# A change to a kernel

A Trainium2 kernel in Tile for eight cores. Each change is traced through the code before it is run; then its result is given, and at the end why.

## The inputs

From the reference program:

~~~python
kernel_name = 'mk_flamingo_gated_d1_seqx_r2_dc914b'
~~~

The reference program's inputs, by name, type and shape, before any split over the cores:

~~~text
x: bfloat16 [4, 2048, 512]
ctx_768: bfloat16 [4, 154, 384]
g_xattn: bfloat16 [1]
g_ffn: bfloat16 [1]
L0_xattn_Wq: bfloat16 [512, 1024]
L0_xattn_Wk: bfloat16 [384, 1024]
L0_xattn_Wv: bfloat16 [384, 1024]
L0_xattn_Wo: bfloat16 [1024, 512]
L0_xattn_bo: bfloat16 [512]
L0_ffn_router_w: bfloat16 [512, 8]
L0_ffn_w1: bfloat16 [8, 512, 2048]
L0_ffn_w2: bfloat16 [8, 2048, 512]
~~~

## The kernel

This version passes the check below.

~~~python
from contextlib import ExitStack
from concourse import mybir, bass
ALU = mybir.AluOpType
ACT = mybir.ActivationFunctionType
AX = mybir.AxisListType
ENG = mybir.EngineType
BF = mybir.dt.bfloat16
F32 = mybir.dt.float32
I32 = mybir.dt.int32
PSUM = bass.MemoryType.PSUM
NT = 8
D = 512
H = 16
KEYS = 154
REM = KEYS - 128
RW = 516
GROUPS = [list(range(8))]
REACH = 60.0
def input_shard_spec():
    eight = ("core_a", "core_b", "hbm")
    return {
        "x": (("core_a", "core_b"), "hbm", None),
        "ctx_768": (("core_a", "core_b"), None, None),
        "L0_ffn_w1": (eight, None, None),
        "L0_ffn_w2": (eight, None, None),
    }
def kernel(tc, ins, outs):
    with tc.manual_schedule():
        _body(tc, ins, outs)
def _body(tc, ins, outs):
    nc = tc.nc
    x = ins["x"][:].rearrange("b s d -> (b s) d")
    ctx = ins["ctx_768"][:].rearrange("b s d -> (b s) d")
    wq, wk, wv, wo = (ins["L0_xattn_W" + c][:] for c in "qkvo")
    bo = ins["L0_xattn_bo"][:]
    rw = ins["L0_ffn_router_w"][:]
    w1 = ins["L0_ffn_w1"][:].rearrange("e d f -> (e d) f")
    w2 = ins["L0_ffn_w2"][:].rearrange("e f d -> (e f) d")
    out = outs[0][:].rearrange("b s d -> (b s) d")
    ag = nc.dram_tensor("ag_rows", [NT * 8 * 128, RW], BF)
    agt = ag[:].rearrange("(t r p) d -> t p r d", t=NT, r=8)
    es = ExitStack()
    const = es.enter_context(tc.tile_pool(name="const", bufs=1))
    work = es.enter_context(tc.tile_pool(name="work", bufs=2))
    early_cm = tc.tile_pool(name="early", bufs=1)
    early = early_cm.__enter__()
    pick_in = const.tile([128, 8, NT], BF, name="pick_in")
    xt = early.tile([128, NT, D], BF, name="xt")
    ctx_s = early.tile([128, 2, 384], BF, name="ctx_s")
    wk_s = early.tile([128, 3, 1024], BF, name="wk_s")
    wq_s = early.tile([128, 4, 1024], BF, name="wq_s")
    wv_s = early.tile([128, 3, 1024], BF, name="wv_s")
    gx = early.tile([128, 2], BF, name="gx")
    bo_s = early.tile([128, D], BF, name="bo_s")
    rw_s = early.tile([128, 4, 8], BF, name="rw_s")
    wo_s = const.tile([128, 8, D], BF, name="wo_s")
    w1_s = const.tile([128, 4, 2048], BF, name="w1_s")
    w2_s = const.tile([128, 16, D], BF, name="w2_s")
    xv = x.rearrange("(t p) d -> p t d", p=128)
    wqv = wq.rearrange("(k p) n -> p k n", p=128)
    nc.scalar.preload_act_table_set("natural_log_exp_and_others")
    diff = early.tile([128, 128], BF, name="diff")
    nc.gpsimd.iota(diff[:], pattern=[[1, 128]], base=0, channel_multiplier=-1,
                   allow_small_or_imprecise_dtypes=True)
    nc.scalar.dma_start(out=ctx_s[0:REM, 1], in_=ctx[128:KEYS])
    nc.scalar.dma_start(out=ctx_s[:, 0], in_=ctx[0:128])
    nc.sync.dma_start(out=xt[:, 0:2], in_=xv[:, 0:2])
    nc.sync.dma_start(out=wk_s[:], in_=wk.rearrange("(k p) n -> p k n", p=128))
    nc.sync.dma_start(out=xt[:, 2:4], in_=xv[:, 2:4])
    nc.sync.dma_start(out=wq_s[:, :, 0:512], in_=wqv[:, :, 0:512])
    nc.sync.dma_start(out=wq_s[:, :, 512:1024], in_=wqv[:, :, 512:1024])
    nc.sync.dma_start(out=xt[:, 4:8], in_=xv[:, 4:8])
    nc.sync.dma_start(out=wv_s[:], in_=wv.rearrange("(k p) n -> p k n", p=128))
    nc.sync.dma_start(out=wo_s[:], in_=wo.rearrange("(k p) n -> p k n", p=128))
    nc.sync.dma_start(out=w1_s[:], in_=w1.rearrange("(k p) f -> p k f", p=128))
    nc.sync.dma_start(out=w2_s[:], in_=w2.rearrange("(k p) d -> p k d", p=128))
    eps = const.tile([128, 1], F32, name="eps")
    nc.gpsimd.memset(eps[:], 1e-5)
    ident = const.tile([128, 128], BF, name="ident")
    nc.vector.tensor_scalar(ident[:], diff[:], 0.0, None, ALU.is_equal)
    kr = const.tile([128, 8, 64], BF, name="kr")
    nc.gpsimd.memset(kr[:], 0.0)
    nc.gpsimd.dma_start(out=gx[:, 0:1], in_=ins["g_xattn"][:].rearrange("(o f) -> o f", o=1).to_broadcast([128, 1]))
    nc.gpsimd.dma_start(out=gx[:, 1:2], in_=ins["g_ffn"][:].rearrange("(o f) -> o f", o=1).to_broadcast([128, 1]))
    nc.gpsimd.dma_start(out=bo_s[:], in_=bo.rearrange("(o d) -> o d", o=1).to_broadcast([128, D]))
    nc.gpsimd.dma_start(out=rw_s[:], in_=rw.rearrange("(k p) e -> p k e", p=128))
    ones = const.tile([128, 128], BF, name="ones")
    nc.gpsimd.memset(ones[:], 1.0)
    vr = const.tile([128, 4, 4, 65], BF, name="vr")
    nc.gpsimd.memset(vr[:], 0.0)
    for j in range(4):
        nc.gpsimd.memset(vr[32 * j:32 * j + REM, :, j, 64:65], 1.0)
    vm = const.tile([128, H, 65], BF, name="vm")
    nc.gpsimd.memset(vm[:, :, 64:65], 1.0)
    halves = early.tile([128, 2], BF, name="halves")
    nc.gpsimd.memset(halves[:], 0.0)
    nc.gpsimd.memset(halves[0:64, 0:1], 1.0)
    nc.gpsimd.memset(halves[64:128, 1:2], 1.0)
    big = early.tile([128, 2], BF, name="big")
    nc.gpsimd.memset(big[:], 0.0)
    nmt = const.tile([128, NT * 128], BF, name="nmt")
    nc.gpsimd.memset(nmt[:], 0.0)
    bo_t = early.tile([128, D], F32, name="bo_t")
    ht = early.tile([128, 4, NT * 128], BF, name="ht")
    xb = const.tile([128, NT, D], F32, name="xb")
    qt = const.tile([128, 8, NT * 128], BF, name="qt")
    kt = const.tile([128, 8, KEYS], BF, name="kt")
    ctxt = early.tile([128, 3, KEYS], BF, name="ctxt")
    x1 = [const.tile([128, D], BF, name=f"x1_{t}") for t in range(NT)]
    auxb = const.tile([128, NT, 4], BF, name="auxb")
    pick = const.tile([128, NT], BF, name="pick")
    es1 = ExitStack()
    cc = es1.enter_context(tc.collective(replica_groups=GROUPS, shared_outs=[ag[:], pick_in[:]], sems=2))
    s_pick, s_row = cc.sems
    def rstd_of(mv, rstd, tag):
        n = mv.shape[1]
        ln = work.tile([128, n, 1], F32, name="ln", tag="ln" + tag)
        nc.scalar.activation(ln[:], mv[:, :, 1:2], ACT.Ln, bias=eps[:])
        nc.scalar.activation(rstd, ln[:], ACT.Exp, scale=-0.5)
    def moments(src, mv, tag):
        st = work.tile([128, 6], F32, name="st", tag="st" + tag, bufs=4)
        nc.vector.bn_stats(st[:], src)
        nc.vector.bn_aggr(mv, st[:])
    psa = ExitStack()
    ps1 = psa.enter_context(tc.tile_pool(name="ps_one", bufs=2, space=PSUM))
    pss = psa.enter_context(tc.tile_pool(name="ps_s", bufs=1, space=PSUM))
    pst = psa.enter_context(tc.tile_pool(name="ps_st", bufs=2, space=PSUM))
    mv1 = early.tile([128, NT, 2], F32, name="mv1")
    rs1 = early.tile([128, NT, 1], F32, name="rs1")
    hbs = {}
    def norm_stats(t0):
        for t in range(t0, t0 + 2):
            moments(xt[:, t], mv1[:, t], "a")
        rstd_of(mv1[:, t0:t0 + 2], rs1[:, t0:t0 + 2], "a")
    def norm_apply(t):
        hb = early.tile([128, D], BF, name="hb", bufs=4)
        nc.vector.tensor_scalar(hb[:], xt[:, t], mv1[:, t, 0:1], rs1[:, t], ALU.subtract, ALU.mult)
        hbs[t] = hb
    def norm_turn(t):
        tp = ps1.tile([128, 4, 128], BF, name="tp", tag="one")
        for k in range(4):
            nc.tensor.transpose(tp[:, k], hbs[t][:, k * 128:(k + 1) * 128], ident[:])
        nc.vector.tensor_copy(ht[:, :, t * 128:(t + 1) * 128], tp[:])
    def queries(ch, m, copy):
        qp = ps1.tile([128, D], F32, name="qp", tag="one")
        for k in range(4):
            nc.tensor.matmul(qp[:], lhsT=wq_s[:, k, m * 128:(m + 1) * 128],
                             rhs=ht[:, k, ch * 512:(ch + 1) * 512], start=(k == 0), stop=(k == 3))
        copy(qt[:, m, ch * 512:(ch + 1) * 512], qp[:])
    def keys(m0, n):
        kp = pst.tile([128, n, KEYS], F32, name="kp", tag="st")
        for m in range(m0, m0 + n):
            for k in range(3):
                nc.tensor.matmul(kp[:, m - m0], lhsT=wk_s[:, k, m * 128:(m + 1) * 128], rhs=ctxt[:, k],
                                 start=(k == 0), stop=(k == 2))
        nc.scalar.copy(kt[:, m0:m0 + n], kp[:])
        nc.gpsimd.tensor_copy(kr[0:64, m0:m0 + n, 0:REM], kt[0:64, m0:m0 + n, 128:KEYS])
        nc.gpsimd.tensor_copy(kr[64:128, m0:m0 + n, 32:32 + REM], kt[64:128, m0:m0 + n, 128:KEYS])
    def vals(c):
        vp = pst.tile([128, 2, D], F32, name="vp", tag="st")
        for k in range(3):
            nc.tensor.matmul(vp[:, 0], lhsT=ctxt[:, k, 0:128], rhs=wv_s[:, k, c * 512:(c + 1) * 512],
                             start=(k == 0), stop=(k == 2))
        for k in range(3):
            for j in range(4):
                nc.tensor.matmul(vp[32 * j:32 * j + REM, 1], lhsT=ctxt[:, k, 128:KEYS],
                                 rhs=wv_s[:, k, c * 512:(c + 1) * 512], start=(k == 0), stop=(k == 2),
                                 tile_position=(0, 32 * j))
        nc.scalar.copy(vm[:, 8 * c:8 * c + 8, 0:64], vp[:, 0].rearrange("p (h d) -> p h d", d=64))
        for j in range(4):
            nc.scalar.copy(
                vr[32 * j:32 * j + REM, 2 * c:2 * c + 2, j, 0:64],
                vp[32 * j:32 * j + REM, 1].rearrange("p (g j d) -> p g j d", g=2, j=4)[:, :, j])
    gram = pss.tile([128, 8, 64], F32, name="gram", tag="sp")
    gs = early.tile([128, 8, 64], BF, name="gs")
    ku = early.tile([128, 8, KEYS], BF, name="ku")
    def gram_of(m):
        for k in range(4):
            for b in range(2):
                w = wq_s[:, k, (2 * m + b) * 64:(2 * m + b + 1) * 64]
                nc.tensor.matmul(gram[64 * b:64 * b + 64, m], lhsT=w, rhs=w, start=(k == 0), stop=(k == 3))
    def gram_keys(m0, n):
        up = pst.tile([128, n, KEYS], F32, name="up", tag="st")
        for m in range(m0, m0 + n):
            for b in range(2):
                r = slice(64 * b, 64 * b + 64)
                nc.tensor.matmul(up[r, m - m0], lhsT=gs[r, m], rhs=kt[r, m], start=True, stop=True)
        nc.vector.tensor_tensor(ku[:, m0:m0 + n], up[:], kt[:, m0:m0 + n], ALU.mult)
    def lengths():
        sq = pst.tile([128, 2, 8, 2], F32, name="sq", tag="st")
        for m in range(8):
            nc.tensor.matmul(sq[:, 0, m], lhsT=ku[:, m, 0:128], rhs=halves[:], start=True, stop=True)
            nc.tensor.matmul(sq[0:REM, 1, m], lhsT=ku[:, m, 128:KEYS], rhs=halves[:], start=True, stop=True)
        nc.vector.tensor_reduce(big[:, 0:1], sq[:, 0].rearrange("p m b -> p (m b)"), AX.X, ALU.max)
        nc.vector.tensor_reduce(big[0:REM, 1:2], sq[0:REM, 1].rearrange("p m b -> p (m b)"), AX.X, ALU.max)
    wide = const.tile([1, 1], I32, name="wide")
    def compare():
        bt = pst.tile([1, 2, 128], BF, name="bt", tag="st")
        for i in range(2):
            nc.tensor.transpose(bt[:, i], big[:, i:i + 1], ident[:])
        top = early.tile([1, 1], F32, name="top")
        nc.vector.tensor_reduce(top[:], bt[:].rearrange("o i p -> o (i p)"), AX.X, ALU.max)
        nc.vector.tensor_single_scalar(wide[:], top[:], (REACH * 8.0) ** 2 / D, op=ALU.is_ge)
    norm_stats(0)
    for k in range(3):
        cp = ps1.tile([128, KEYS], BF, name="cp", tag="one")
        nc.tensor.transpose(cp[:, 0:128], ctx_s[:, 0, k * 128:(k + 1) * 128], ident[:])
        nc.tensor.transpose(cp[:, 128:KEYS], ctx_s[0:REM, 1, k * 128:(k + 1) * 128], ident[0:REM, 0:REM])
        nc.vector.tensor_copy(ctxt[:, k], cp[:])
    norm_apply(0)
    norm_apply(1)
    keys(0, 3)
    norm_turn(0)
    norm_turn(1)
    norm_stats(2)
    keys(3, 3)
    norm_apply(2)
    norm_apply(3)
    keys(6, 2)
    norm_turn(2)
    norm_turn(3)
    queries(0, 0, nc.scalar.copy)
    queries(0, 1, nc.scalar.copy)
    norm_stats(4)
    for m in range(4):
        gram_of(m)
    queries(0, 2, nc.scalar.copy)
    queries(0, 3, nc.scalar.copy)
    norm_apply(4)
    norm_apply(5)
    for m in range(4, 8):
        gram_of(m)
    nc.scalar.copy(gs[:], gram[:])
    queries(0, 4, nc.scalar.copy)
    norm_stats(6)
    queries(0, 5, nc.scalar.copy)
    gram_keys(0, 3)
    norm_turn(4)
    norm_apply(6)
    norm_apply(7)
    gram_keys(3, 3)
    queries(0, 6, nc.scalar.copy)
    gram_keys(6, 2)
    norm_turn(5)
    queries(0, 7, nc.scalar.copy)
    lengths()
    norm_turn(6)
    norm_turn(7)
    vals(0)
    compare()
    flag = nc.values_load(wide[:], engines=[ENG.PE, ENG.DVE], min_val=0, max_val=1)
    vals(1)
    sel_m = const.tile([128, 8, 128], BF, name="sel_m")
    nc.gpsimd.tensor_scalar(
        sel_m[0:64], ident[0:64, 0:16:2].unsqueeze(2).to_broadcast([64, 8, 128]), -1.0, None, ALU.mult)
    nc.gpsimd.tensor_scalar(
        sel_m[64:128], ident[64:128, 65:80:2].unsqueeze(2).to_broadcast([64, 8, 128]), -1.0, None, ALU.mult)
    sel_r = const.tile([128, 8, 2, 32], BF, name="sel_r")
    nc.gpsimd.memset(sel_r[:], 0.0)
    nc.gpsimd.tensor_scalar(
        sel_r[0:64, :, :, 0:REM],
        ident[0:64, 0:16].rearrange("p (a b) -> p a b", b=2).unsqueeze(3).to_broadcast([64, 8, 2, REM]),
        -1.0, None, ALU.mult)
    nm = const.tile([128, 128], BF, name="nm")
    def row_max(t):
        tsl = slice(t * 128, (t + 1) * 128)
        nc.vector.memset(nm[:], 0.0)
        for h0, n in ((0, 6), (6, 6), (12, 4)):
            sp = pst.tile([128, 2, 512], F32, name="sp", tag="st")
            for i in range(n):
                h = h0 + i
                b, j = i % 2, i // 2
                r = 64 * (h % 2)
                nc.tensor.matmul(sp[:, b, j * KEYS:(j + 1) * KEYS], lhsT=qt[r:r + 64, h // 2, tsl],
                                 rhs=kt[r:r + 64, h // 2], start=True, stop=True)
            nc.vector.tensor_reduce(
                nm[:, h0:h0 + n].rearrange("p (j b) -> p b j", b=2),
                sp[:, :, 0:(n // 2) * KEYS].rearrange("p b (j s) -> p b j s", s=KEYS),
                AX.X, ALU.max)
        nc.vector.tensor_copy(nm[:, 64:80], nm[:, 0:16])
        np_ = ps1.tile([128, 128], BF, name="np_", tag="one")
        nc.tensor.transpose(np_[:], nm[:], ident[:])
        nc.vector.tensor_copy(nmt[:, tsl], np_[:])
    def guard(ch):
        with tc.If(flag > 0):
            for t in range(4 * ch, 4 * ch + 4):
                row_max(t)
    pt = [[None] * 8, [None] * 8]
    pr = [[None] * 2, [None] * 2]
    pools = {}
    def probs(ch, j):
        csl = slice(ch * 512, (ch + 1) * 512)
        sp = pst.tile([128, 2, 512], F32, name="stp", tag="st")
        for b in range(2):
            r = 64 * b
            nc.tensor.matmul(sp[:, b], lhsT=kt[r:r + 64, j, 0:128], rhs=qt[r:r + 64, j, csl],
                             start=True, stop=False)
        for b in range(2):
            r = 64 * b
            nc.tensor.matmul(sp[:, b], lhsT=sel_m[r:r + 64, j], rhs=nmt[r:r + 64, csl],
                             start=False, stop=True)
        p = pools["att"].tile([128, 2, 512], BF, name="pt", bufs=16)
        nc.scalar.activation(p[:], sp[:], ACT.Exp, scale=0.125)
        pt[ch][j] = p
    def probs_rem(ch, gg):
        csl = slice(ch * 512, (ch + 1) * 512)
        sp = pst.tile([128, 2, 512], F32, name="srp", tag="st")
        for i in range(2):
            for b in range(2):
                pair = 2 * (2 * gg + i) + b
                nc.tensor.matmul(sp[64 * b:64 * b + 64, i], lhsT=kr[:, pair], rhs=qt[:, pair, csl],
                                 start=True, stop=False)
            for b in range(2):
                pair = 2 * (2 * gg + i) + b
                nc.tensor.matmul(sp[64 * b:64 * b + 64, i], lhsT=sel_r[:, pair].rearrange("p a b -> p (a b)"),
                                 rhs=nmt[:, csl], start=False, stop=True)
        p = pools["att"].tile([128, 2, 512], BF, name="pr", bufs=4)
        nc.scalar.activation(p[:], sp[:], ACT.Exp, scale=0.125)
        pr[ch][gg] = p
    o_sb, ots, x1ts, sts = {}, {}, {}, {}
    def values(t, pool, tag, g0):
        ch = t // 4
        lsl = slice((t % 4) * 128, (t % 4 + 1) * 128)
        if g0 == 0:
            o_sb[t] = pools["att"].tile([128, H, 64], BF, name="o_s", bufs=2)
        av = pool.tile([128, 2, 512], F32, name="av", tag=tag)
        for i in range(2):
            g = g0 + i
            nc.tensor.matmul(av[:, i, 0:260], lhsT=pr[ch][g // 2][:, g % 2, lsl],
                             rhs=vr[:, g].rearrange("p j d -> p (j d)"), start=True, stop=False,
                             skip_group_check=True)
            for jj in range(4):
                h = 4 * g + jj
                nc.tensor.matmul(av[:, i, jj * 65:(jj + 1) * 65], lhsT=pt[ch][h // 2][:, h % 2, lsl],
                                 rhs=vm[:, h], start=False, stop=(jj == 3), skip_group_check=True)
        avv = av[:, :, 0:260].rearrange("p i (j d) -> p i j d", d=65)
        rec = work.tile([128, 2, 4, 1], F32, name="rec")
        nc.vector.reciprocal(rec[:], avv[:, :, :, 64:65])
        nc.vector.tensor_tensor(
            o_sb[t][:, 4 * g0:4 * g0 + 8].rearrange("p (i j) d -> p i j d", i=2), avv[:, :, :, 0:64],
            rec[:].to_broadcast([128, 2, 4, 64]), ALU.mult)
    def turn(t, op_):
        for m in range(8):
            nc.tensor.transpose(op_[:, m], o_sb[t][:, 2 * m:2 * m + 2].rearrange("p h d -> p (h d)"), ident[:])
        ot = pools["att"].tile([128, 8, 128], BF, name="ot", bufs=2)
        nc.scalar.copy(ot[:], op_[:])
        ots[t] = ot
    def project(t):
        wp = ps1.tile([128, D], F32, name="wp", tag="one")
        for m in range(8):
            nc.tensor.matmul(wp[:], lhsT=ots[t][:, m], rhs=wo_s[:, m], start=(m == 0), stop=(m == 7))
        nc.vector.scalar_tensor_tensor(x1[t][:], wp[:], tg[:, 0:1], xb[:, t], ALU.mult, ALU.add)
        row_inc.append(cc.remote_dma_broadcast_einops(
            agt[t][:, :, 0:D], x1[t][:], remote_sem=s_row, repeat="R p f -> S p R f"))
        moments(x1[t][:], mv2[:, t], "b")
        if t % 2 == 1:
            rstd_of(mv2[:, t - 1:t + 1], aux[:, t - 1:t + 1, 2:3], "b")
    row_inc = []
    mv2 = const.tile([128, NT, 2], F32, name="mv2")
    aux = const.tile([128, NT, 4], F32, name="aux")
    lg = const.tile([128, NT, 8], F32, name="lg")
    nc.gpsimd.memset(auxb[:], 0.0)
    def turn_x1(t, xp):
        for k in range(4):
            nc.tensor.transpose(xp[:, k], x1[t][:, k * 128:(k + 1) * 128], ident[:])
        x1t = pools["att"].tile([128, 4, 128], BF, name="x1t", bufs=2)
        nc.scalar.copy(x1t[:], xp[:])
        x1ts[t] = x1t
    def route(t):
        lp = ps1.tile([128, 8], F32, name="lp", tag="one")
        for q in range(8):
            nc.tensor.matmul(lp[:], lhsT=x1ts[t][:, q % 4], rhs=rwh[:, q // 4, q % 4],
                             start=(q == 0), stop=(q == 7))
        nc.vector.tensor_scalar(lg[:, t], lp[:], aux[:, t, 2:3], None, ALU.mult)
    def choose(t0, n):
        ts = slice(t0, t0 + n)
        lm = work.tile([128, n, 1], F32, name="lm")
        nc.vector.tensor_reduce(lm[:], lg[:, ts], AX.X, ALU.max)
        ld = work.tile([128, n, 8], F32, name="ld")
        nc.vector.tensor_tensor(ld[:], lg[:, ts], lm[:].to_broadcast([128, n, 8]), ALU.subtract)
        eq = work.tile([128, n, 8], F32, name="eq")
        nc.vector.scalar_tensor_tensor(eq[:], ld[:], 0.0, erev[:, 0:n], ALU.is_ge, ALU.mult)
        nc.vector.tensor_reduce(pick[:, ts].unsqueeze(2), eq[:], AX.X, ALU.max)
        ex = work.tile([128, n, 8], F32, name="ex")
        nc.scalar.activation(ex[:], ld[:], ACT.Exp)
        inc = None
        if t0 + n == NT:
            nc.scalar.preload_act_table_set("gelu_apprx_tanh_and_others")
            inc = cc.remote_dma_broadcast_einops(
                pick_in[:], pick[:], remote_sem=s_pick, repeat="R p f -> S p R f")
        sm = work.tile([128, n, 1], F32, name="sm")
        nc.vector.tensor_reduce(sm[:], ex[:], AX.X, ALU.add)
        nc.vector.reciprocal(sm[:], sm[:])
        nc.vector.tensor_copy(auxb[:, ts, 1:2], mv2[:, ts, 0:1])
        nc.vector.tensor_copy(auxb[:, ts, 2:3], aux[:, ts, 2:3])
        nc.vector.tensor_scalar(auxb[:, ts, 0:1], sm[:], tg[:, 1:2], None, ALU.mult)
        for t in range(t0, t0 + n):
            row_inc.append(cc.remote_dma_broadcast_einops(
                agt[t][:, :, D:RW], auxb[:, t], remote_sem=s_row, repeat="R p f -> S p R f"))
        return inc
    guard(0)
    tg = const.tile([128, 2], F32, name="tg")
    att_cm = tc.tile_pool(name="att", bufs=2)
    pools["att"] = att_cm.__enter__()
    def small_consts():
        nc.vector.tensor_scalar(tg[:], gx[:], 30.0, None, ALU.min)
        nc.scalar.activation(tg[:], tg[:], ACT.Exp, scale=2.0)
        yield
        nc.vector.tensor_scalar(tg[:], tg[:], 1.0, None, ALU.add)
        nc.vector.reciprocal(tg[:], tg[:])
        nc.vector.tensor_scalar(tg[:], tg[:], -2.0, 1.0, ALU.mult, ALU.add)
        nc.vector.tensor_scalar(bo_t[:], bo_s[:], tg[:, 0:1], None, ALU.mult)
        for t in range(NT):
            nc.gpsimd.tensor_tensor(xb[:, t], xt[:, t], bo_t[:], ALU.add)
        yield
        rm = pss.tile([128, 8], F32, name="rm", tag="sp")
        for k in range(4):
            nc.tensor.matmul(rm[:], lhsT=ones[:], rhs=rw_s[:, k], start=(k == 0), stop=(k == 3))
        rmean = work.tile([128, 8], F32, name="rmean", bufs=1)
        nc.vector.tensor_scalar(rmean[:], rm[:], 1.0 / D, None, ALU.mult)
        rwc = work.tile([128, 4, 8], F32, name="rwc", bufs=1)
        nc.vector.tensor_tensor(rwc[:], rw_s[:], rmean[:].unsqueeze(1).to_broadcast([128, 4, 8]), ALU.subtract)
        nc.vector.tensor_copy(rwh[:, 0], rwc[:])
        nc.vector.tensor_tensor(rwh[:, 1], rwc[:], rwh[:, 0], ALU.subtract)
        yield
        nc.vector.tensor_scalar(uinc[:], diff[:], 0.0, None, ALU.is_ge)
        nc.vector.tensor_scalar(uexc[:], diff[:], 0.0, None, ALU.is_gt)
        yield
        nc.vector.tensor_scalar(sup[:], diff[:], 1.0, None, ALU.is_equal)
        nc.vector.tensor_tensor(step[:], ident[:], sup[:], ALU.subtract)
        yield
    rwh = const.tile([128, 2, 4, 8], BF, name="rwh")
    uinc = const.tile([128, 128], BF, name="uinc")
    uexc = const.tile([128, 128], BF, name="uexc")
    sup = const.tile([128, 128], BF, name="sup")
    step = const.tile([128, 128], BF, name="step")
    slot_f = const.tile([128, 1024], F32, name="slot_f")
    slot_b = const.tile([64, 256], BF, name="slot_b")
    slotp = const.tile([128, NT], F32, name="slotp")
    erev = const.tile([128, 4, 8], F32, name="erev")
    steps = small_consts()
    for j in range(0, 8, 2):
        queries(1, j, nc.vector.tensor_copy)
        queries(1, j + 1, nc.vector.tensor_copy)
        probs(0, j)
        next(steps, None)
        probs(0, j + 1)
        next(steps, None)
    nc.gpsimd.iota(slot_f[:], pattern=[[1, 1024]], base=0, channel_multiplier=0,
                   allow_small_or_imprecise_dtypes=True)
    nc.gpsimd.iota(slot_b[:], pattern=[[1, 256]], base=0, channel_multiplier=0,
                   allow_small_or_imprecise_dtypes=True)
    nc.gpsimd.iota(slotp[:], pattern=[[128, NT]], base=0, channel_multiplier=1,
                   allow_small_or_imprecise_dtypes=True)
    nc.gpsimd.iota(erev[:], pattern=[[0, 4], [-1, 8]], base=8, channel_multiplier=0,
                   allow_small_or_imprecise_dtypes=True)
    wcol = const.tile([128, 2], BF, name="wcol")
    ci = const.tile([128, 4], I32, name="ci")
    nc.gpsimd.iota(ci[:, 0:1], pattern=[[0, 1]], base=0, channel_multiplier=1)
    nc.vector.tensor_single_scalar(ci[:, 1:2], ci[:, 0:1], 63, op=ALU.bitwise_and)
    nc.vector.tensor_single_scalar(ci[:, 2:3], ci[:, 1:2], 3, op=ALU.arith_shift_right)
    nc.vector.tensor_single_scalar(ci[:, 3:4], ci[:, 0:1], 7, op=ALU.bitwise_and)
    cf = const.tile([128, 4], F32, name="cf")
    nc.vector.tensor_copy(cf[:], ci[:])
    nc.vector.tensor_copy(wcol[:, 0:1], cf[:, 1:2])
    nc.vector.tensor_scalar(wcol[:, 1:2], cf[:, 3:4], 8.0, cf[:, 2:3], ALU.mult, ALU.add)
    dw = pss.tile([128, 2], F32, name="dw", tag="sp")
    nc.tensor.matmul(dw[:], lhsT=step[:], rhs=wcol[:], start=True, stop=True)
    nc.vector.tensor_copy(wcol[:], dw[:])
    pid = nc.vector.partition_id()
    mine = const.tile([128, 1], F32, name="mine")
    nc.vector.tensor_copy(mine[:], erev[:, 0, bass.ds(pid, 1)])
    is_mine = const.tile([128, 8], F32, name="is_mine")
    nc.vector.tensor_scalar(is_mine[:], erev[:, 0], mine[:], None, ALU.is_equal)
    is_prior = const.tile([128, 8], F32, name="is_prior")
    nc.vector.tensor_scalar(is_prior[:], erev[:, 0], mine[:], None, ALU.is_gt)
    probs_rem(0, 0)
    guard(1)
    probs_rem(0, 1)
    def one(name, shape, dtype):
        return ps1.tile(shape, dtype, name=name, tag="one")
    for t in range(4):
        values(t, pss, "sp", 0)
        probs(1, 2 * t)
        probs(1, 2 * t + 1)
        if t >= 3:
            route(t - 3)
        values(t, pss, "sp", 2)
        if t >= 1:
            project(t - 1)
        turn(t, one("op_", [128, 8, 128], BF))
        if t >= 2:
            turn_x1(t - 2, one("xp", [128, 4, 128], BF))
    probs_rem(1, 0)
    probs_rem(1, 1)
    for t in range(4, NT):
        if t == 4:
            project(3)
        values(t, pst, "st", 0)
        values(t, pst, "st", 2)
        route(t - 3)
        if t > 4:
            project(t - 1)
        if t == 6:
            choose(0, 4)
        ox = pss.tile([128, 2, 512], F32, name="ox", tag="sp")
        turn(t, ox[:, 0].bitcast(BF).rearrange("p (m n) -> p m n", m=8))
        turn_x1(t - 2, ox[:, 1].bitcast(BF)[:, 0:512].rearrange("p (m n) -> p m n", m=4))
    ox = pst.tile([128, 2, 512], F32, name="ox2", tag="st")
    turn_x1(6, ox[:, 1].bitcast(BF)[:, 0:512].rearrange("p (m n) -> p m n", m=4))
    route(5)
    choose(4, 2)
    project(7)
    route(6)
    turn_x1(7, ox[:, 0].bitcast(BF)[:, 0:512].rearrange("p (m n) -> p m n", m=4))
    route(7)
    p_inc = choose(6, 2)
    psa.close()
    att_cm.__exit__(None, None, None)
    early_cm.__exit__(None, None, None)
    late = es.enter_context(tc.tile_pool(name="late", bufs=2))
    psf = es.enter_context(tc.tile_pool(name="ps_f", bufs=1, space=PSUM))
    def find(mk, cols, n, tag, slots, res):
        tot = psf.tile([cols, 1], F32, name="tot", tag="g", bufs=2)
        nc.tensor.matmul(tot[:], lhsT=mk, rhs=ones[:, 0:1], start=True, stop=True)
        tots = late.tile([cols, 1], BF, name="tots" + tag, bufs=1)
        nc.vector.tensor_copy(tots[:], tot[:])
        dmk = late.tile([128, cols], BF, name="dmk" + tag, bufs=1)
        nc.vector.tensor_tensor(dmk[:, 1:cols], mk[:, 1:cols], mk[:, 0:cols - 1], ALU.subtract)
        nc.vector.tensor_copy(dmk[:, 0:1], mk[:, 0:1])
        yield
        cps = psf.tile([cols, 2], F32, name="cps", tag="g", bufs=2)
        nc.tensor.matmul(cps[:, 0:1], lhsT=uexc[0:cols, 0:cols], rhs=tots[:], start=True, stop=True)
        nc.tensor.matmul(cps[:, 1:2], lhsT=sup[0:cols, 0:cols], rhs=tots[:], start=True, stop=True)
        wps = psf.tile([cols, 128], F32, name="wps", tag="g", bufs=2)
        nc.tensor.matmul(wps[:], lhsT=dmk[:], rhs=uinc[:], start=True, stop=True)
        col = late.tile([cols, 1], F32, name="col" + tag, bufs=1)
        nc.vector.tensor_copy(col[:], cps[:, 0:1])
        wsb = late.tile([cols, 131], BF, name="wsb" + tag, bufs=1)
        nc.vector.tensor_copy(wsb[:, 128:129], cps[:, 1:2])
        nc.vector.tensor_copy(wsb[:, 0:128], wps[:])
        nc.vector.tensor_copy(wsb[:, 129:131], wcol[0:cols])
        past = late.tile([cols, n * 128], BF, name="past" + tag, bufs=1)
        nc.vector.tensor_scalar(past[:], slots, col[:], None, ALU.is_ge)
        cnt = late.tile([128, n], F32, name="cnt" + tag, bufs=1)
        gidx = late.tile([128, n], I32, name="gidx" + tag, bufs=1)
        tidx = late.tile([128, n], I32, name="tidx" + tag, bufs=1)
        for a in range(0, n, 2):
            yield
            gps = psf.tile([128, 2, 256], F32, name="gps", tag="g", bufs=2)
            for u in range(2):
                nc.tensor.matmul(gps[:, u, 0:131], lhsT=past[:, (a + u) * 128:(a + u + 1) * 128], rhs=wsb[:],
                                 start=True, stop=True)
            sl = late.tile([128, 2, 1], F32, name="sl", bufs=2)
            nc.vector.tensor_tensor(sl[:], slotp[:, a:a + 2].unsqueeze(2), gps[:, :, 128:129], ALU.subtract)
            for u in range(2):
                junk = late.tile([128, 128], BF, name="junk")
                nc.vector.tensor_scalar(junk[:], gps[:, u, 0:128], sl[:, u], None, ALU.is_le, ALU.add,
                                        accum_out=cnt[:, a + u:a + u + 1])
            nc.vector.scalar_tensor_tensor(gidx[:, a:a + 2], gps[:, :, 130:131].rearrange("p a o -> p (a o)"),
                                           128.0, cnt[:, a:a + 2], ALU.mult, ALU.add)
            if tag == "b":
                nc.vector.scalar_tensor_tensor(
                    tidx[:, a:a + 2], gps[:, :, 129:130].rearrange("p a o -> p (a o)"),
                    128.0, cnt[:, a:a + 2], ALU.mult, ALU.add)
        res += [gidx, tidx]
    def fetch(rows, idx):
        nc.gpsimd.indirect_dma_start(
            out=rows, out_offset=None, in_=ag[:], in_offset=bass.IndirectOffsetOnAxis(ap=idx, axis=0))
    def place(rows, idx):
        ins_ = nc.gpsimd.indirect_dma_start(
            out=out, out_offset=bass.IndirectOffsetOnAxis(ap=idx, axis=0), in_=rows, in_offset=None)
        tc.declare_no_dep(ins_.ins, group="scatter", reason="tokens are distinct")
        tc.add_to_no_dep_group("scatter", ins_.ins)
    cc.wait_inc(s_pick, p_inc, acquire=[pick_in[:]])
    pk = pick_in[:].rearrange("p r t -> p (r t)")
    mk = late.tile([128, 128], BF, name="mk", bufs=1)
    nc.vector.tensor_scalar(mk[:, 0:64], pk, mine[:], None, ALU.is_equal)
    first_two = []
    for _ in find(mk[:, 0:64], 64, 2, "a", slot_b[:], first_two):
        pass
    xg = [late.tile([128, RW], BF, name=f"xg{a}", bufs=1) for a in range(NT)]
    res = [late.tile([128, RW], BF, name=f"res{a}", bufs=1) for a in range(2)]
    cc.wait_inc(s_row, sum(row_inc), acquire=[ag[:]])
    for a in range(2):
        fetch(xg[a][:], first_two[0][:, a:a + 1])
    es1.close()
    ridx = late.tile([128, 8, NT], I32, name="ridx", bufs=1)
    yall = [late.tile([128, 8, D], BF, name=f"yall{a}", bufs=1) for a in range(NT)]
    cc = es.enter_context(tc.collective(
        replica_groups=GROUPS, shared_outs=[ridx[:]] + [t[:] for t in yall], sems=9))
    s_idx, s_y = cc.sems[0], cc.sems[1:9]
    kept = late.tile([128, NT], F32, name="kept", bufs=1)
    i_inc = []
    def fill():
        ohx = late.tile([128, 64, 8], BF, name="ohx", bufs=1)
        nc.vector.tensor_tensor(ohx[:], pk.unsqueeze(2).to_broadcast([128, 64, 8]),
                                erev[:, 0].unsqueeze(1).to_broadcast([128, 64, 8]), ALU.is_equal)
        tot = psf.tile([64, 8], F32, name="tot", tag="g", bufs=2)
        for e in range(8):
            nc.tensor.matmul(tot[:, e:e + 1], lhsT=ohx[:, :, e], rhs=ones[:, 0:1], start=True, stop=True)
        tots = late.tile([64, 8], BF, name="tots", bufs=1)
        nc.vector.tensor_copy(tots[:], tot[:])
        before = late.tile([64, 64, 8], BF, name="before", bufs=1)
        nc.vector.tensor_tensor(before[:], uexc[0:64, 0:64].unsqueeze(2).to_broadcast([64, 64, 8]),
                                tots[:].unsqueeze(1).to_broadcast([64, 64, 8]), ALU.mult)
        yield
        num = psf.tile([128, 8], F32, name="num", tag="g", bufs=2)
        nc.tensor.matmul(num[:], lhsT=ones[0:64], rhs=tots[:], start=True, stop=True)
        free = late.tile([128, 8], F32, name="free", bufs=1)
        nc.vector.tensor_scalar(free[:], num[:], -1.0, 1024.0, ALU.mult, ALU.add)
        junk9 = late.tile([128, 8], F32, name="junk9")
        first = late.tile([128, 1], F32, name="first", bufs=1)
        nc.vector.scalar_tensor_tensor(junk9[:], free[:], 0.0, is_prior[:], ALU.max, ALU.mult, accum_out=first[:])
        last = late.tile([128, 1], F32, name="last", bufs=1)
        junk7 = late.tile([128, 8], F32, name="junk7")
        nc.vector.scalar_tensor_tensor(junk7[:], free[:], 0.0, is_mine[:], ALU.max, ALU.mult, accum_out=last[:])
        nc.vector.tensor_tensor(last[:], last[:], first[:], ALU.add)
        pos = psf.tile([128, 512], F32, name="pos", tag="g", bufs=2)
        nc.tensor.matmul(pos[:], lhsT=uinc[:], rhs=ohx[:].rearrange("p c e -> p (c e)"), start=True, stop=False)
        nc.tensor.matmul(pos[:], lhsT=ones[0:64], rhs=before[:].rearrange("p c e -> p (c e)"),
                         start=False, stop=True)
        over = late.tile([128, 64, 8], BF, name="over", bufs=1)
        nc.vector.scalar_tensor_tensor(over[:], pos[:].rearrange("p (c e) -> p c e", e=8), 1024.5, ohx[:],
                                       ALU.is_ge, ALU.mult)
        dm = late.tile([128, 64], BF, name="dm", bufs=1)
        nc.vector.tensor_reduce(dm[:], over[:], AX.X, ALU.max)
        yield
        dt = psf.tile([64, 1], F32, name="dt", tag="g", bufs=2)
        nc.tensor.matmul(dt[:], lhsT=dm[:], rhs=ones[:, 0:1], start=True, stop=True)
        dts = late.tile([64, 1], F32, name="dts", bufs=1)
        nc.vector.tensor_copy(dts[:], dt[:])
        db = late.tile([64, 64], BF, name="db", bufs=1)
        nc.vector.tensor_scalar(db[:], uexc[0:64, 0:64], dts[:], None, ALU.mult)
        yield
        rank = psf.tile([128, 64], F32, name="rank", tag="g", bufs=2)
        nc.tensor.matmul(rank[:], lhsT=uinc[:], rhs=dm[:], start=True, stop=False)
        nc.tensor.matmul(rank[:], lhsT=ones[0:64], rhs=db[:], start=False, stop=True)
        after = late.tile([128, 64], BF, name="after", bufs=1)
        nc.vector.scalar_tensor_tensor(after[:], rank[:], first[:], dm[:], ALU.is_gt, ALU.mult)
        nc.vector.scalar_tensor_tensor(mk[:, 64:128], rank[:], last[:], after[:], ALU.is_le, ALU.mult)
        junk8 = late.tile([128, 8], F32, name="junk8")
        n_mine = late.tile([128, 1], F32, name="n_mine", bufs=1)
        nc.vector.scalar_tensor_tensor(junk8[:], num[:], 0.0, is_mine[:], ALU.add, ALU.mult, accum_out=n_mine[:])
        nc.vector.tensor_scalar(kept[:], slotp[:], n_mine[:], None, ALU.is_lt)
        every = []
        yield from find(mk[:], 128, NT, "b", slot_f[:], every)
        gidx, tidx = every
        i_inc.append(cc.remote_dma_broadcast_einops(
            ridx[:], tidx[:], remote_sem=s_idx, repeat="R p f -> S p R f"))
        fetch(res[0][:], gidx[:, 0:1])
        fetch(xg[2][:], gidx[:, 2:3])
        fetch(res[1][:], gidx[:, 1:2])
        for a in range(3, NT):
            fetch(xg[a][:], gidx[:, a:a + 1])
    prepared = {}
    def prepare(a):
        aux = late.tile([128, 4], F32, name="auxg", bufs=3)
        nc.vector.tensor_copy(aux[:], xg[a][:, D:RW])
        hb = late.tile([128, D], BF, name="hb2")
        nc.vector.tensor_scalar(hb[:], xg[a][:, 0:D], aux[:, 1:2], aux[:, 2:3], ALU.subtract, ALU.mult)
        prepared[a] = (aux, hb)
    def turn_h(a):
        aux, hb = prepared[a]
        tp = psf.tile([128, 4, 128], BF, name="tp2", tag="t", bufs=1)
        for k in range(4):
            nc.tensor.transpose(tp[:, k], hb[:, k * 128:(k + 1) * 128], ident[:])
        h2 = late.tile([128, 4, 128], BF, name="h2")
        nc.vector.tensor_copy(h2[:], tp[:])
        prepared[a] = (aux, h2)
    y_inc, yps = {}, {}
    def send(a):
        aux, _ = prepared[a]
        nc.vector.tensor_tensor(aux[:, 0:1], aux[:, 0:1], kept[:, a:a + 1], ALU.mult)
        yo = late.tile([128, D], BF, name="yo", bufs=3)
        nc.vector.scalar_tensor_tensor(yo[:], yps[a][:], aux[:, 0:1], (res[a] if a < 2 else xg[a])[:, 0:D],
                                       ALU.mult, ALU.add)
        y_inc[a] = cc.remote_dma_broadcast_einops(
            yall[a][:], yo[:], remote_sem=s_y[a], repeat="R p f -> S p R f")
    def scatter(a, r0, r1):
        if r0 == 0:
            cc.wait_inc(s_y[a], y_inc[a], acquire=[yall[a][:]])
        for r in range(r0, r1):
            place(yall[a][:, r], ridx[:, r, a:a + 1])
    filling = fill()
    next(filling)
    prepare(0)
    turn_h(0)
    next(filling)
    prepare(1)
    for a in range(NT):
        _, h2 = prepared[a]
        gl = late.tile([128, 16, 128], BF, name="gl")
        for f4 in range(4):
            hp = psf.tile([128, 4, 128], F32, name="hp", tag="h", bufs=3)
            for f in range(4):
                for k in range(4):
                    nc.tensor.matmul(hp[:, f], lhsT=w1_s[:, k, (4 * f4 + f) * 128:(4 * f4 + f + 1) * 128],
                                     rhs=h2[:, k], start=(k == 0), stop=(k == 3))
            nc.scalar.activation(gl[:, 4 * f4:4 * f4 + 4], hp[:], ACT.Gelu_apprx_tanh)
            if a == 0 or (a == 1 and f4 < 3):
                next(filling, None)
            if f4 == 1 and a + 1 < NT and a != 1:
                if a > 1:
                    prepare(a + 1)
                turn_h(a + 1)
        yp = psf.tile([128, D], F32, name="yp", tag="y", bufs=2)
        for f in range(16):
            nc.tensor.matmul(yp[:], lhsT=gl[:, f], rhs=w2_s[:, f], start=(f == 0), stop=(f == 15))
            if f in (3, 7, 11) and a == 0:
                next(filling, None)
            if f == 10 and a == 1:
                prepare(2)
                turn_h(2)
        yps[a] = yp
        if a == 1:
            send(0)
            cc.wait_inc(s_idx, i_inc[0], acquire=[ridx[:]])
            send(1)
            scatter(0, 0, 8)
        elif a > 1:
            if a > 2:
                scatter(a - 2, 4, 8)
            send(a)
            scatter(a - 1, 0, 4)
    scatter(NT - 2, 4, 8)
    scatter(NT - 1, 0, 8)
    es.close()
~~~

## The check

Each version is built for the chip and then run in the instruction-level simulator with its race detector on. The run must end, and the outputs must be finite and agree with the reference within bounds. A version can fail by a data race, a semaphore race, a deadlock, NaN or inf, wrong values, a read of memory that it has not written, or a refusal by the build. The simulator fills memory that was never written with NaN and refuses most reads of bytes that still belong to an earlier tile. Tile gives a tile its slot at its first write; tiles of one tag take their slots in the order in which the code first writes them, while other ready work may be reordered; a deadlock over slots is found when the kernel is built.

## Change 1, to the kernel above

~~~diff
--- before.py
+++ after.py
@@ -62,9 +62,9 @@
     diff = early.tile([128, 128], BF, name="diff")
     nc.gpsimd.iota(diff[:], pattern=[[1, 128]], base=0, channel_multiplier=-1,
                    allow_small_or_imprecise_dtypes=True)
-    nc.scalar.dma_start(out=ctx_s[0:REM, 1], in_=ctx[128:KEYS])
-    nc.scalar.dma_start(out=ctx_s[:, 0], in_=ctx[0:128])
-    nc.sync.dma_start(out=xt[:, 0:2], in_=xv[:, 0:2])
+    nc.sync.dma_start(out=ctx_s[:, 0], in_=ctx[0:128])
+    nc.scalar.dma_start(out=xt[:, 0:2], in_=xv[:, 0:2])
+    nc.sync.dma_start(out=ctx_s[0:REM, 1], in_=ctx[128:KEYS])
     nc.sync.dma_start(out=wk_s[:], in_=wk.rearrange("(k p) n -> p k n", p=128))
     nc.sync.dma_start(out=xt[:, 2:4], in_=xv[:, 2:4])
     nc.sync.dma_start(out=wq_s[:, :, 0:512], in_=wqv[:, :, 0:512])
@@ -123,7 +123,7 @@
         nc.vector.bn_aggr(mv, st[:])
     psa = ExitStack()
     ps1 = psa.enter_context(tc.tile_pool(name="ps_one", bufs=2, space=PSUM))
-    pss = psa.enter_context(tc.tile_pool(name="ps_s", bufs=1, space=PSUM))
+    pss = psa.enter_context(tc.tile_pool(name="ps_s", bufs=2, space=PSUM))
     pst = psa.enter_context(tc.tile_pool(name="ps_st", bufs=2, space=PSUM))
     mv1 = early.tile([128, NT, 2], F32, name="mv1")
     rs1 = early.tile([128, NT, 1], F32, name="rs1")
@@ -250,6 +250,20 @@
     compare()
     flag = nc.values_load(wide[:], engines=[ENG.PE, ENG.DVE], min_val=0, max_val=1)
     vals(1)
+    slot_f = const.tile([128, 1024], F32, name="slot_f")
+    slot_b = const.tile([64, 256], BF, name="slot_b")
+    slotp = const.tile([128, NT], F32, name="slotp")
+    erev = const.tile([128, 4, 8], F32, name="erev")
+    nc.gpsimd.iota(slot_f[:], pattern=[[1, 1024]], base=0, channel_multiplier=0,
+                   allow_small_or_imprecise_dtypes=True)
+    nc.gpsimd.iota(slot_b[:], pattern=[[1, 256]], base=0, channel_multiplier=0,
+                   allow_small_or_imprecise_dtypes=True)
+    nc.gpsimd.iota(slotp[:], pattern=[[128, NT]], base=0, channel_multiplier=1,
+                   allow_small_or_imprecise_dtypes=True)
+    nc.gpsimd.iota(erev[:], pattern=[[0, 4], [-1, 8]], base=8, channel_multiplier=0,
+                   allow_small_or_imprecise_dtypes=True)
+    ci = const.tile([128, 4], I32, name="ci")
+    nc.gpsimd.iota(ci[:, 0:1], pattern=[[0, 1]], base=0, channel_multiplier=1)
     sel_m = const.tile([128, 8, 128], BF, name="sel_m")
     nc.gpsimd.tensor_scalar(
         sel_m[0:64], ident[0:64, 0:16:2].unsqueeze(2).to_broadcast([64, 8, 128]), -1.0, None, ALU.mult)
@@ -318,13 +332,13 @@
         nc.scalar.activation(p[:], sp[:], ACT.Exp, scale=0.125)
         pr[ch][gg] = p
     o_sb, ots, x1ts, sts = {}, {}, {}, {}
-    def values(t, pool, tag, g0):
+    def values(t, pool, tag, g0, n):
         ch = t // 4
         lsl = slice((t % 4) * 128, (t % 4 + 1) * 128)
         if g0 == 0:
             o_sb[t] = pools["att"].tile([128, H, 64], BF, name="o_s", bufs=2)
-        av = pool.tile([128, 2, 512], F32, name="av", tag=tag)
-        for i in range(2):
+        av = pool.tile([128, n, 512], F32, name="av", tag=tag)
+        for i in range(n):
             g = g0 + i
             nc.tensor.matmul(av[:, i, 0:260], lhsT=pr[ch][g // 2][:, g % 2, lsl],
                              rhs=vr[:, g].rearrange("p j d -> p (j d)"), start=True, stop=False,
@@ -334,11 +348,11 @@
                 nc.tensor.matmul(av[:, i, jj * 65:(jj + 1) * 65], lhsT=pt[ch][h // 2][:, h % 2, lsl],
                                  rhs=vm[:, h], start=False, stop=(jj == 3), skip_group_check=True)
         avv = av[:, :, 0:260].rearrange("p i (j d) -> p i j d", d=65)
-        rec = work.tile([128, 2, 4, 1], F32, name="rec")
+        rec = work.tile([128, n, 4, 1], F32, name="rec")
         nc.vector.reciprocal(rec[:], avv[:, :, :, 64:65])
         nc.vector.tensor_tensor(
-            o_sb[t][:, 4 * g0:4 * g0 + 8].rearrange("p (i j) d -> p i j d", i=2), avv[:, :, :, 0:64],
-            rec[:].to_broadcast([128, 2, 4, 64]), ALU.mult)
+            o_sb[t][:, 4 * g0:4 * g0 + 4 * n].rearrange("p (i j) d -> p i j d", i=n), avv[:, :, :, 0:64],
+            rec[:].to_broadcast([128, n, 4, 64]), ALU.mult)
     def turn(t, op_):
         for m in range(8):
             nc.tensor.transpose(op_[:, m], o_sb[t][:, 2 * m:2 * m + 2].rearrange("p h d -> p (h d)"), ident[:])
@@ -352,9 +366,10 @@
         nc.vector.scalar_tensor_tensor(x1[t][:], wp[:], tg[:, 0:1], xb[:, t], ALU.mult, ALU.add)
         row_inc.append(cc.remote_dma_broadcast_einops(
             agt[t][:, :, 0:D], x1[t][:], remote_sem=s_row, repeat="R p f -> S p R f"))
-        moments(x1[t][:], mv2[:, t], "b")
-        if t % 2 == 1:
-            rstd_of(mv2[:, t - 1:t + 1], aux[:, t - 1:t + 1, 2:3], "b")
+    def spread(t0, n):
+        for t in range(t0, t0 + n):
+            moments(x1[t][:], mv2[:, t], "b")
+        rstd_of(mv2[:, t0:t0 + n], aux[:, t0:t0 + n, 2:3], "b")
     row_inc = []
     mv2 = const.tile([128, NT, 2], F32, name="mv2")
     aux = const.tile([128, NT, 4], F32, name="aux")
@@ -429,15 +444,20 @@
         nc.vector.tensor_scalar(sup[:], diff[:], 1.0, None, ALU.is_equal)
         nc.vector.tensor_tensor(step[:], ident[:], sup[:], ALU.subtract)
         yield
+        nc.vector.tensor_single_scalar(ci[:, 1:2], ci[:, 0:1], 63, op=ALU.bitwise_and)
+        nc.vector.tensor_single_scalar(ci[:, 2:3], ci[:, 1:2], 3, op=ALU.arith_shift_right)
+        nc.vector.tensor_single_scalar(ci[:, 3:4], ci[:, 0:1], 7, op=ALU.bitwise_and)
+        cf = const.tile([128, 4], F32, name="cf")
+        nc.vector.tensor_copy(cf[:], ci[:])
+        nc.vector.tensor_copy(wcol[:, 0:1], cf[:, 1:2])
+        nc.vector.tensor_scalar(wcol[:, 1:2], cf[:, 3:4], 8.0, cf[:, 2:3], ALU.mult, ALU.add)
+        yield
     rwh = const.tile([128, 2, 4, 8], BF, name="rwh")
     uinc = const.tile([128, 128], BF, name="uinc")
     uexc = const.tile([128, 128], BF, name="uexc")
     sup = const.tile([128, 128], BF, name="sup")
     step = const.tile([128, 128], BF, name="step")
-    slot_f = const.tile([128, 1024], F32, name="slot_f")
-    slot_b = const.tile([64, 256], BF, name="slot_b")
-    slotp = const.tile([128, NT], F32, name="slotp")
-    erev = const.tile([128, 4, 8], F32, name="erev")
+    wcol = const.tile([128, 2], BF, name="wcol")
     steps = small_consts()
     for j in range(0, 8, 2):
         queries(1, j, nc.vector.tensor_copy)
@@ -446,27 +466,6 @@
         next(steps, None)
         probs(0, j + 1)
         next(steps, None)
-    nc.gpsimd.iota(slot_f[:], pattern=[[1, 1024]], base=0, channel_multiplier=0,
-                   allow_small_or_imprecise_dtypes=True)
-    nc.gpsimd.iota(slot_b[:], pattern=[[1, 256]], base=0, channel_multiplier=0,
-                   allow_small_or_imprecise_dtypes=True)
-    nc.gpsimd.iota(slotp[:], pattern=[[128, NT]], base=0, channel_multiplier=1,
-                   allow_small_or_imprecise_dtypes=True)
-    nc.gpsimd.iota(erev[:], pattern=[[0, 4], [-1, 8]], base=8, channel_multiplier=0,
-                   allow_small_or_imprecise_dtypes=True)
-    wcol = const.tile([128, 2], BF, name="wcol")
-    ci = const.tile([128, 4], I32, name="ci")
-    nc.gpsimd.iota(ci[:, 0:1], pattern=[[0, 1]], base=0, channel_multiplier=1)
-    nc.vector.tensor_single_scalar(ci[:, 1:2], ci[:, 0:1], 63, op=ALU.bitwise_and)
-    nc.vector.tensor_single_scalar(ci[:, 2:3], ci[:, 1:2], 3, op=ALU.arith_shift_right)
-    nc.vector.tensor_single_scalar(ci[:, 3:4], ci[:, 0:1], 7, op=ALU.bitwise_and)
-    cf = const.tile([128, 4], F32, name="cf")
-    nc.vector.tensor_copy(cf[:], ci[:])
-    nc.vector.tensor_copy(wcol[:, 0:1], cf[:, 1:2])
-    nc.vector.tensor_scalar(wcol[:, 1:2], cf[:, 3:4], 8.0, cf[:, 2:3], ALU.mult, ALU.add)
-    dw = pss.tile([128, 2], F32, name="dw", tag="sp")
-    nc.tensor.matmul(dw[:], lhsT=step[:], rhs=wcol[:], start=True, stop=True)
-    nc.vector.tensor_copy(wcol[:], dw[:])
     pid = nc.vector.partition_id()
     mine = const.tile([128, 1], F32, name="mine")
     nc.vector.tensor_copy(mine[:], erev[:, 0, bass.ds(pid, 1)])
@@ -479,40 +478,52 @@
     probs_rem(0, 1)
     def one(name, shape, dtype):
         return ps1.tile(shape, dtype, name=name, tag="one")
+    def side(name, shape, dtype):
+        return pss.tile(shape, dtype, name=name, tag="sp")
+    dw = pss.tile([128, 2], F32, name="dw", tag="sp")
+    nc.tensor.matmul(dw[:], lhsT=step[:], rhs=wcol[:], start=True, stop=True)
+    nc.vector.tensor_copy(wcol[:], dw[:])
     for t in range(4):
-        values(t, pss, "sp", 0)
+        values(t, pss, "sp", 0, 1)
         probs(1, 2 * t)
+        values(t, pss, "sp", 1, 1)
         probs(1, 2 * t + 1)
+        values(t, pss, "sp", 2, 1)
         if t >= 3:
             route(t - 3)
-        values(t, pss, "sp", 2)
+        values(t, pss, "sp", 3, 1)
         if t >= 1:
             project(t - 1)
         turn(t, one("op_", [128, 8, 128], BF))
         if t >= 2:
             turn_x1(t - 2, one("xp", [128, 4, 128], BF))
+        if t == 2:
+            spread(0, 2)
     probs_rem(1, 0)
     probs_rem(1, 1)
     for t in range(4, NT):
         if t == 4:
             project(3)
-        values(t, pst, "st", 0)
-        values(t, pst, "st", 2)
+        values(t, pst, "st", 0, 2)
+        values(t, pst, "st", 2, 2)
         route(t - 3)
         if t > 4:
             project(t - 1)
+        turn(t, side("op_", [128, 8, 128], BF))
+        turn_x1(t - 2, side("xp", [128, 4, 128], BF))
+        if t == 4:
+            spread(2, 2)
         if t == 6:
+            spread(4, 2)
+        if t == 7:
             choose(0, 4)
-        ox = pss.tile([128, 2, 512], F32, name="ox", tag="sp")
-        turn(t, ox[:, 0].bitcast(BF).rearrange("p (m n) -> p m n", m=8))
-        turn_x1(t - 2, ox[:, 1].bitcast(BF)[:, 0:512].rearrange("p (m n) -> p m n", m=4))
-    ox = pst.tile([128, 2, 512], F32, name="ox2", tag="st")
-    turn_x1(6, ox[:, 1].bitcast(BF)[:, 0:512].rearrange("p (m n) -> p m n", m=4))
+    turn_x1(6, side("xp", [128, 4, 128], BF))
     route(5)
+    project(7)
     choose(4, 2)
-    project(7)
     route(6)
-    turn_x1(7, ox[:, 0].bitcast(BF)[:, 0:512].rearrange("p (m n) -> p m n", m=4))
+    turn_x1(7, side("xp", [128, 4, 128], BF))
+    spread(6, 2)
     route(7)
     p_inc = choose(6, 2)
     psa.close()
~~~

### Trace

1. The diff in order.
 - The opening loads swap queues: `ctx_s` goes to sync and `xt[:, 0:2]` to scalar.
 - `ps_s` goes from `bufs=1` to `bufs=2`, tag "sp".
 - `slot_f`, `slot_b`, `slotp`, `erev`, `ci` and their iotas move up, after `vals(1)`.
 - `values` gains a parameter `n`, which sets the width of `av`, `rec` and the `o_sb` slice.
 - `project` loses `moments` and `rstd_of`. A new `spread(t0, n)` writes `mv2` and `aux[..., 2:3]`.
 - The `ci`/`cf`/`wcol` arithmetic becomes a sixth section of `small_consts`. `wcol` is declared before `steps`, and `dw` moves after `probs_rem(0, 1)`.
 - The first token loop makes four `values` calls of n=1, with `spread(0, 2)` at t=2.
 - The second loop uses `side(...)` tiles in tag "sp", spreads at t=4 and t=6, and `choose(0, 4)` at t=7.
 - The tail moves `project(7)` before `choose(4, 2)` and puts `spread(6, 2)` after `turn_x1(7, ...)`.

2. Loads. Do the swapped queues leave a reader without data? Destinations are whole `early` tiles or disjoint slices: `ctx_s[:, 0]`, `ctx_s[0:REM, 1]`, `xt[:, 0:2]`. The Trainium skill says that the issuing engine gives no ordering between DMAs and that the completion semaphore does. Those semaphores are generated from the accesses, so the queue does not matter here.

3. PSUM space. `ps_one` has 2 slots of one bank, since `tp`, `qp`, `wp` and `op_` are at most 2 KiB. `ps_st` has `[128, 2, 512]` F32, two banks by 2 slots, or 4 banks. Tag "sp" now holds `gram` (8*64*4 = 2048 B), `rm`, `dw`, `av` at n=1 (2048 B), `op_` (8*128*2 = 2048 B) and `xp` (1024 B). Each takes one bank, by 2 slots. The total is 2+2+4 = 8 banks, exactly the eight per partition. The two-bank `ox` is gone from "sp", so nothing there is wider than one bank.

4. Slots of tag "sp". Can the rotation lock? At t=0, `av` for g0=0,1,2,3 alternates over two slots. Each is released by its reciprocal and multiply, traced directly behind its matmuls. At t=4, `op_` is read by the copy into `ot` and `xp` by the copy into `x1t`. Neither waits for a later "sp" tile. No cycle forms.

5. Iotas and `ci`. `erev` is written on GpSimd before `mine` reads it; `ci[:, 0:1]` is written before the sixth section of `small_consts` reads it. The loop over j in 0,2,4,6 calls `next(steps, None)` eight times. The generator has six yields, so every section runs, including `uinc`, `uexc`, `sup`, `step` and the `wcol` part. `dw` then reads `step` and `wcol`, both written. The name `ci` is bound in `_body` before the generator body runs. Destinations are SBUF, and no GpSimd operand is in PSUM.

6. `values` with n=1. For g0=1, g=1 and h = 4..7, giving `pt[ch][2]`, `pt[ch][3]` and `pr[ch][0]`. For g0=3, h = 12..15 and `pr[ch][1]`. The output slice is `4*g0 : 4*g0+4`, so the four calls cover heads 0..15. `rec` is `[128, 1, 4, 1]`, matching `avv`. At n=2 the slice is 8 heads wide, as before. In each bank the first matmul over columns 0..259 has start=True and the four later ones add onto it, which agrees with the Trainium skill's PSUM page on `first_mm` and bank-wide clearing: one group per bank.

7. `att` slots. `x1t` has bufs=2. At t=6, `route(3)` frees the slot that `turn_x1(5)` takes at t=7. In the tail `turn_x1(6)` holds the other slot, `route(5)` frees one, and `turn_x1(7)` takes it. `ot` and `o_s` alternate with their readers traced in between. `pt` needs 8+8 = 16 tiles for 16 slots.

8. Who writes `aux[:, t, 2:3]` before `route(t)` reads it? The reader is `nc.vector.tensor_scalar(lg[:, t], lp[:], aux[:, t, 2:3], None, ALU.mult)`.
 - t=0,1: `project(0)` and `project(1)` run in trips 1 and 2, `spread(0, 2)` ends trip 2, `route(0)` is in trip 3 and `route(1)` in trip 4. Written.
 - t=2,3: `project(2)` is in trip 3 and `project(3)` opens trip 4; `spread(2, 2)` ends trip 4; `route(2)` is in trip 5 and `route(3)` in trip 6. Written.
 - t=4,5: `project(4)` is in trip 5 and `project(5)` in trip 6; `spread(4, 2)` is in trip 6; `route(4)` is in trip 7 and `route(5)` in the tail. Written.
 - t=6,7: the tail is `route(5)`, `project(7)`, `choose(4, 2)`, `route(6)`, `turn_x1(7, ...)`, `spread(6, 2)`, `route(7)`.

9. Does anything else write `aux[:, 6, 2:3]` before `route(6)`? `aux` is `const.tile([128, NT, 4], F32)` with no memset; the memset nearby is for `auxb`. The removed lines in `project` ran `rstd_of(mv2[:, 6:8], aux[:, 6:8, 2:3], "b")` at t=7. The only remaining writer is `spread(6, 2)`, two lines below. Dependencies follow trace order, so that later write is held behind the read, not before it; both `route(6)` and its reading instruction precede it.

10. What the bytes hold. `aux` is in `const`, opened first and never closed before use, so its slot is not a recycled one. Column 6 is unwritten, and the fill is NaN. `lg[:, 6]` becomes NaN, and `choose(6, 2)` carries it through `lm`, `eq` and `pick` to the broadcast.

11. `choose` timing otherwise. `choose(0, 4)` at t=7 reads `lg` 0..3, last written by `route(3)` in trip 6. `choose(4, 2)` reads `lg` 4,5 and `mv2` 4,5, all written. `row_inc` still collects 16 entries: eight from `project`, eight from `choose`, so `s_row` keeps its total.

12. Weighing. Banks, slots, generator sections and semaphore counts close. The fault in steps 8 and 9 holds on every schedule: `route(6)` reads `aux[:, 6, 2:3]` before its sole writer. The expected first failure is the read of never-written memory, with NaN in the logits as the alternative way of reporting the same event.

Verdict before the run: it reads memory that it has not written, or goes out of bounds (chance of passing: 3 in 100).

### Result

The version read memory that it had not written, or went out of bounds.

~~~text
concourse.bass_interp.WorkerFailure: Worker process crashed during simulation: 1 (exit code 1), 2 (exit code 1), 3 (exit code 1), 4 (exit code 1), 5 (exit code 1), 6 (exit code 1), 7 (exit code 1), 8 (exit code 1)
Worker 1 raised RuntimeError: Attempt to read data for sbuf tensor aux_573 (id: 79) accessed memory that's uninitialized
(The other workers' errors are in this exception's `raised`, and on stderr.)
~~~

## Trying a fix

Steps 8 and 9 found this fault: the `aux_573` (id: 79) that Worker 1 calls uninitialized is `aux`, read by `route(6)` in column 6. A repair must trace `spread(6, 2)` after `project(7)` and before `route(6)`.

~~~diff
--- before.py
+++ after.py
@@ -522,7 +522,7 @@
     project(7)
     choose(4, 2)
+    spread(6, 2)
     route(6)
     turn_x1(7, side("xp", [128, 4, 128], BF))
-    spread(6, 2)
     route(7)
     p_inc = choose(6, 2)
~~~

Both inputs of `spread(6, 2)`, `x1[6]` and `x1[7]`, are written by then, so it fills `aux[:, 6:8, 2:3]` before `route(6)` and `route(7)` read it. The moved lines take no PSUM tile and only `work` slots whose readers follow at once, so bank and slot counts stand. The remaining risk is a second fault behind this early stop, in the exchange or the later phases, which the change hardly touches. Chance of passing: 93 in 100.

The patched version passed the check.

The pass confirms that the patch cures the fault in the simulator; the patched version was not run on a chip. It says nothing of the moved loads or iotas taken singly. Batching stays, but the statistics now come before the `x1t` copy of `turn_x1(7, ...)`. The "must" in the try is too strong: `spread(6, 1)` before `route(6)` and `spread(7, 1)` before `route(7)` would also order the writes.

## Why change 1 failed

The rule comes from the way Tile tracks accesses: dependencies follow trace order, so a write traced after a read is held behind it and cannot feed it. Before the change `project(7)` itself ran `rstd_of` on columns 6 and 7, ahead of `route(6)`.

A chip would be harmed too: by the code's order `route(6)` would scale by leftover SBUF bytes, so the logits, and possibly the expert pick, of token tile 6 would be wrong (not run).

The trace in hindsight. Steps 8 and 9 decided it, and both hold. Step 10's spread of NaN into `pick` was not run, because the simulator stopped at the read; it is also doubtful, since `eq` is formed from the `ALU.is_ge` comparison, whose result need not be NaN. The pass of the patched version settles for the simulator the doubts on bank count, "sp" rotation and `values` with n=1, which it shares with the failing version.

To carry over. When a change moves or batches the writes of a tile, list each later reader's index against the line that now writes it, and check that this line is traced before the read; look at the prologue and the tail of a loop as well as its trips.
